# A change to a kernel

A Trainium2 kernel in Tile for eight cores. Each change is traced through the code before it is run; then its result is given, and at the end why.

## The inputs

From the reference program:

~~~python
kernel_name = 'mk_cond_resid_d4_seqx_r4_5e9815'
~~~

The reference program's inputs, by name, type and shape, before any split over the cores:

~~~text
x: bfloat16 [64, 64, 256]
cond_1024: bfloat16 [64, 256]
L0_cond_Wx: bfloat16 [256, 256]
L0_cond_Wh: bfloat16 [256, 256]
L0_cond_b: bfloat16 [256]
L1_cond_WQ_w: bfloat16 [256, 1024]
L1_cond_WQ_b: bfloat16 [1024]
L1_cond_WK_w: bfloat16 [256, 1024]
L1_cond_WK_b: bfloat16 [1024]
L1_cond_WV_w: bfloat16 [256, 1024]
L1_cond_WV_b: bfloat16 [1024]
L1_cond_WO_w: bfloat16 [1024, 256]
L1_cond_WO_b: bfloat16 [256]
L2_cond_Wx: bfloat16 [256, 1024]
L2_cond_Wh: bfloat16 [256, 1024]
L2_cond_b: bfloat16 [1024]
L3_cond_Wx: bfloat16 [256, 256]
L3_cond_Wh: bfloat16 [256, 256]
L3_cond_b: bfloat16 [256]
~~~

## The kernel

This version passes the check below. Lines that stand in the diff are not repeated here, as marked.

~~~python
from concourse import mybir
from concourse.masks import make_identity
F = mybir.dt.float32
B = mybir.dt.bfloat16
AF = mybir.ActivationFunctionType
OP = mybir.AluOpType
AX = mybir.AxisListType
T = 64
# ... lines 9 to 18 stand in the diff
def kernel(tc, ins, outs):
    nc = tc.nc
    pe, act, dve, pool, sp = nc.tensor, nc.scalar, nc.vector, nc.gpsimd, nc.sync
# ... lines 22 to 185 stand in the diff
                                mm(ps[:, cc_, 0:wd], w[:, k, c * 128:(c + 1) * 128], X1[:, k, ta:tb, :])
                        yield
                        for cc_ in range(2):
                            c = c2 * 2 + cc_
# ... lines 190 to 340 stand in the diff
                R = slice(0, nt * NB)
                X4 = wk.tile([128, 2, TB, NB], B, name="X4")[:, :, 0:nt, :]
                dve.tensor_tensor(X4, X3[:, :, t0:t1, :], H3[:, :, t0:t1, :], OP.add)
                px = pa.tile([128, 2, 128], B, name="pxo", tag="at")
                for c in range(2):
                    pe.transpose(px[R, c, :], X4[:, c, :, :].rearrange("p t n -> p (t n)"), I[:])
# ... lines 347 to 387 stand in the diff
                    s3i += 1
                nstep = 1 if t < 48 else 2
                if t == T - 1:
                    nstep = len(l3q)
                for _ in range(nstep):
                    if l3q:
                        l3_step(l3q.pop(0))
                        l3done += 1
# ... lines 396 to 409 stand in the diff
~~~

## The check

Each version is built for the chip and then run in the instruction-level simulator with its race detector on. The run must end, and the outputs must be finite and agree with the reference within bounds. A version can fail by a data race, a semaphore race, a deadlock, NaN or inf, wrong values, a read of memory that it has not written, or a refusal by the build. The simulator fills memory that was never written with NaN and refuses most reads of bytes that still belong to an earlier tile. Tile gives a tile its slot at its first write; tiles of one tag take their slots in the order in which the code first writes them, while other ready work may be reordered; a deadlock over slots is found when the kernel is built.

## Change 1, to the kernel above

~~~diff
--- before.py
+++ after.py
@@ -9,10 +9,10 @@
 NB = 8
 TB = 16
 NBLK = T // TB
-CB = TB * NB
 ABLK = [(0, 8), (8, 16), (16, 32), (32, 48), (48, 64)]
-OBLK = [(0, 16), (16, 32), (32, 48), (48, 56), (56, 60), (60, 64)]
+OBLK = [(0, 16), (16, 32), (32, 48), (48, 56), (56, 60), (60, 62), (62, 63), (63, 64)]
 S3 = [0, 8, 16, 24, 32, 40, 48, 52, 56, 58, 60, 61, 62, 63, 64]
+LEAD = 33
 def input_shard_spec():
     s = ("core_a", "core_b", "hbm")
     return {"x": (s, None, None), "cond_1024": (s, None)}
@@ -22,164 +22,185 @@
     out = outs[0]
     def mm(o, l, r, start=False):
         return pe.matmul(o, l, r, start=start, stop=True, skip_group_check=True)
+    def tn(ap):
+        return ap.rearrange("p c (t n) -> p c t n", n=NB)
     with (
         tc.tile_pool(name="cst", bufs=1) as cst,
         tc.tile_pool(name="wk", bufs=2) as wk,
         tc.psum_pool(name="pp", bufs=1) as pp,
-        tc.psum_pool(name="pa", bufs=2) as pa,
+        tc.psum_pool(name="pa", bufs=3) as pa,
     ):
         every = [cst.tile([128, 8, 256], B, name=f"every{b}") for b in range(len(OBLK))]
-        with tc.collective(replica_groups=[list(range(8))], shared_outs=[e[0:(b - a) * NB] for e, (a, b) in zip(every, OBLK)], sems=len(OBLK)) as cc:
+        with tc.collective(replica_groups=[list(range(8))], shared_outs=[e[0:(b - a) * NB] for e, (a, b) in zip(every, OBLK)],
+                           sems=len(OBLK)) as cc:
+            brow = cst.tile([128, 128], B, name="brow")
+            crow = cst.tile([128, 256], B, name="crow")
+            dve.memset(brow[:], 0.0)
+            dve.memset(crow[:], 0.0)
+            warm = cst.tile([128, 1], F, name="warm")
+            dve.memset(warm[:], 0.0)
             xr = cst.tile([128, NBLK, 256], B, name="xr")
             xv = ins["x"].rearrange("n (b t) d -> b t n d", b=NBLK)
-            for b in range(NBLK):
-                for tt in range(TB):
-                    pass
-            for b in range(NBLK):
+            def xload(b):
                 sp.dma_start(out=xr[:, b, :], in_=xv[b])
             def wload(eng, name, k, m):
                 w = cst.tile([128, k, m], B, name="w_" + name)
                 eng.dma_start(out=w[:], in_=ins[name].rearrange("(k p) m -> p k m", p=128))
                 return w
-            brow = cst.tile([128, 128], B, name="brow")
-            crow = cst.tile([128, 256], B, name="crow")
-            pool.memset(brow[:], 0.0)
-            pool.memset(crow[:], 0.0)
             boff = {}
             o = 0
-            W0x = wload(act, "L0_cond_Wx", 2, 256)
-            W0h = wload(act, "L0_cond_Wh", 2, 256)
             for nm, n in [("L0_cond_b", 2), ("L1_cond_WQ_b", 8), ("L1_cond_WK_b", 8), ("L1_cond_WV_b", 8),
                           ("L1_cond_WO_b", 2), ("L2_cond_b", 8), ("L3_cond_b", 2)]:
                 boff[nm] = o
-                sp.dma_start(out=brow[o:o + n, :], in_=ins[nm].rearrange("(c p) -> c p", p=128))
+                pool.dma_start(out=brow[o:o + n, :], in_=ins[nm].rearrange("(c p) -> c p", p=128))
                 o += n
-            sp.dma_start(out=crow[0:8, :], in_=ins["cond_1024"][:, :])
-            WK = wload(act, "L1_cond_WK_w", 2, 1024)
-            WQ = wload(sp, "L1_cond_WQ_w", 2, 1024)
-            WV = wload(act, "L1_cond_WV_w", 2, 1024)
+            xload(0)
+            W0x = wload(act, "L0_cond_Wx", 2, 256)
+            act.dma_start(out=crow[0:8, :], in_=ins["cond_1024"][:, :])
+            W0h = wload(sp, "L0_cond_Wh", 2, 256)
+            act.activation(warm[:], warm[:], AF.Sigmoid)
+            WK = wload(sp, "L1_cond_WK_w", 2, 1024)
+            WQ = wload(act, "L1_cond_WQ_w", 2, 1024)
+            xload(1)
+            WV = wload(sp, "L1_cond_WV_w", 2, 1024)
             WO = wload(sp, "L1_cond_WO_w", 8, 256)
             W2x = wload(sp, "L2_cond_Wx", 2, 1024)
-            W2h = wload(act, "L2_cond_Wh", 2, 1024)
+            W2h = wload(sp, "L2_cond_Wh", 2, 1024)
+            xload(2)
+            xload(3)
             W3x = wload(sp, "L3_cond_Wx", 2, 256)
-            W3h = wload(act, "L3_cond_Wh", 2, 256)
+            W3h = wload(sp, "L3_cond_Wh", 2, 256)
             I = cst.tile([128, 128], B, name="I")
             make_identity(nc, I[:])
             E2 = cst.tile([128, 2], B, name="E2")
             pool.memset(E2[:], 0.0)
             pool.memset(E2[0:64, 0:1], 0.125)
             pool.memset(E2[64:128, 1:2], 0.125)
-            maskf = cst.tile([128, 8], F, name="maskf")
             mt = cst.tile([128, TB, 8], F, name="mt")
             pool.memset(mt[:], 0.0)
             pool.affine_select(out=mt[:], in_=mt[:], compare_op=OP.not_equal, fill=1.0, base=0,
                                pattern=[[-8, TB], [-1, 8]], channel_multiplier=1)
-            dve.tensor_reduce(maskf[:], mt[:].rearrange("p t n -> p n t"), AX.X, OP.max)
+            maskf = cst.tile([128, 8], F, name="maskf")
+            Kb = cst.tile([128, 8, T + 2, NB], B, name="Kb")
+            pool.memset(Kb[:, :, 0, :], 0.0)
+            pool.memset(Kb[:, :, T + 1, :], 0.0)
+            avx = cst.tile([128, 8 * 130], B, name="avx")
+            pool.memset(avx[:], 0.0)
+            pbuf = [cst.tile([128, 128], B, name=f"pbuf{i}") for i in range(2)]
+            for q in pbuf:
+                pool.memset(q[:], 0.0)
+            D0 = [cst.tile([128, 16, 2], F, name=f"D0{i}") for i in range(2)]
+            for d in D0:
+                pool.memset(d[:], 0.0)
             Sel = cst.tile([128, 24, 2, 64], B, name="Sel")
             pool.memset(Sel[:], 0.0)
             pool.affine_select(out=Sel[:], in_=Sel[:], compare_op=OP.not_equal, fill=1.0, base=0,
                                pattern=[[-2, 24], [-1, 2], [0, 64]], channel_multiplier=1)
-            pbuf = [cst.tile([128, 128], B, name=f"pbuf{i}") for i in range(2)]
-            for q in pbuf:
-                pool.memset(q[:], 0.0)
             xT = cst.tile([128, 2, T, NB], B, name="xT")
             bc = cst.tile([128, 40], F, name="bc")
             bcb = cst.tile([128, 40], B, name="bcb")
             cT = cst.tile([128, 2, NB], B, name="cT")
-            for b in range(NBLK):
-                px = pa.tile([128, 2, CB], B, name="px", tag="at")
+            def xtrans(b):
+                px = pa.tile([128, 2, 128], B, name="px", tag="at")
                 for c in range(2):
                     pe.transpose(px[:, c, :], xr[:, b, c * 128:(c + 1) * 128], I[:])
-                dve.tensor_copy(xT[:, :, b * TB:(b + 1) * TB, :], px[:].rearrange("p c (t n) -> p c t n", n=NB))
-                if b == 0:
-                    pb = pa.tile([128, 128], B, name="pb", tag="at")
-                    pe.transpose(pb[:], brow[:], I[:])
-                    dve.tensor_copy(bcb[:], pb[:, 0:40])
-                    dve.tensor_copy(bc[:], pb[:, 0:40])
-                    pc = pa.tile([128, 2, 128], B, name="pc", tag="at")
-                    for c in range(2):
-                        pe.transpose(pc[:, c, :], crow[:, c * 128:(c + 1) * 128], I[:])
-                    dve.tensor_copy(cT[:], pc[:, :, 0:NB])
+                dve.tensor_copy(xT[:, :, b * TB:(b + 1) * TB, :], tn(px[:]))
+            xtrans(0)
+            pc = pa.tile([128, 2, 128], B, name="pc", tag="at")
+            for c in range(2):
+                pe.transpose(pc[:, c, :], crow[:, c * 128:(c + 1) * 128], I[:])
+            dve.tensor_copy(cT[:], pc[:, :, 0:NB])
+            pb = pa.tile([128, 128], B, name="pb", tag="at")
+            pe.transpose(pb[:], brow[:], I[:])
+            dve.tensor_copy(bcb[:], pb[:, 0:40])
+            dve.tensor_copy(bc[:], pb[:, 0:40])
+            dve.tensor_reduce(maskf[:], mt[:].rearrange("p t n -> p n t"), AX.X, OP.max)
             H0 = cst.tile([128, 2, T, NB], B, name="H0")
             X1 = cst.tile([128, 2, T, NB], B, name="X1")
-            Kb = cst.tile([128, 8, T + 2, NB], B, name="Kb")
             X2 = cst.tile([128, 2, T, NB], B, name="X2")
             H2 = cst.tile([128, 2, T, NB], B, name="H2")
             X3 = cst.tile([128, 2, T, NB], B, name="X3")
             H3 = cst.tile([128, 2, T, NB], B, name="H3")
-            pool.memset(Kb[:, :, 0, :], 0.0)
-            pool.memset(Kb[:, :, T + 1, :], 0.0)
-            D0 = [cst.tile([128, 16, 2], F, name=f"D0{i}") for i in range(2)]
-            for d in D0:
-                pool.memset(d[:], 0.0)
-            HALF = 32
-            P0 = None
-            def bias_bank(P, off):
-                mm(P[:].rearrange("p c t n -> p c (t n)"), I[:],
-                   bcb[:, off:off + 2].unsqueeze(2).broadcast_to([128, 2, HALF * NB]), start=True)
-            def l0_proj(P, h, t0, t1):
+            def bcast(off, n, w):
+                return bcb[:, off:off + n].unsqueeze(2).broadcast_to([128, n, w])
+            P03 = pp.tile([128, 4, 16 * NB], F, name="P03")
+            GFO = pp.tile([128, 4, 16 * NB], F, name="GFO")
+            GI = pp.tile([128, 2, 32 * NB], F, name="GI")
+            GG = pp.tile([128, 2, 32 * NB], F, name="GG")
+            CT = pp.tile([128, 2, 64], F, name="CT")
+            mm(P03[:, 0:2, :], I[:], bcast(boff["L0_cond_b"], 2, 128), start=True)
+            mm(P03[:, 2:4, :], I[:], bcast(boff["L3_cond_b"], 2, 128))
+            def ring(P, c0, nch, size, t0, t1):
+                s = (t0 % size) * NB
+                return P[:, c0:c0 + nch, s:s + (t1 - t0) * NB]
+            def reseed(P, c0, nch, size, t0, t1, off):
+                dve.tensor_copy(ring(P, c0, nch, size, t0, t1), bcast(off, nch, (t1 - t0) * NB))
+            def proj(P, c0, size, W, col, X, t0, t1):
                 for m in range(2):
                     for k in range(2):
-                        mm(P[:, m, t0 - h * HALF:t1 - h * HALF, :], W0x[:, k, m * 128:(m + 1) * 128], xT[:, k, t0:t1, :])
-            def l0_step(P, h, t):
+                        mm(ring(P, c0 + m, 1, size, t0, t1), W[:, k, col + m * 128:col + (m + 1) * 128], X[:, k, t0:t1, :])
+            def rec(P, c0, size, W, col, Hs, t):
                 for m in range(2):
                     for k in range(2):
-                        rhs = cT[:, k, :] if t == 0 else H0[:, k, t - 1, :]
-                        mm(P[:, m, t - h * HALF, :], W0h[:, k, m * 128:(m + 1) * 128], rhs)
-                act.activation(H0[:, :, t, :], P[:, :, t - h * HALF, :], AF.Tanh)
+                        mm(ring(P, c0 + m, 1, size, t, t + 1), W[:, k, col + m * 128:col + (m + 1) * 128],
+                           cT[:, k, :] if t == 0 else Hs[:, k, t - 1, :])
             def l0_gen():
-                for h in range(2):
-                    P0 = pp.tile([128, 2, HALF, NB], F, name="P0")
-                    bias_bank(P0, boff["L0_cond_b"])
-                    for t0 in range(h * HALF, (h + 1) * HALF, TB):
-                        l0_proj(P0, h, t0, t0 + TB)
-                        for t in range(t0, t0 + TB):
-                            l0_step(P0, h, t)
-                            yield t
+                for t in range(T):
+                    if t % 8 == 0:
+                        if t >= 16:
+                            reseed(P03, 0, 2, 16, t, t + 8, boff["L0_cond_b"])
+                        proj(P03, 0, 16, W0x, 0, xT, t, t + 8)
+                    rec(P03, 0, 16, W0h, 0, H0, t)
+                    act.activation(H0[:, :, t, :], ring(P03, 0, 2, 16, t, t + 1), AF.Tanh)
+                    yield t
             l0 = l0_gen()
             l0_done = [-1]
             def l0_until(t):
                 while l0_done[0] < min(t, T - 1):
                     l0_done[0] = next(l0)
             akx = cst.tile([128, 8, NB, 2], B, name="akx")
-            avx = cst.tile([128, 8, NB, 16], B, name="avx")
             Y = cst.tile([128, 256], B, name="Y")
-            pool.memset(akx[:], 0.0)
-            pool.memset(avx[:], 0.0)
-            for (w, bo, kind) in [(WK, boff["L1_cond_WK_b"], 0), (WV, boff["L1_cond_WV_b"], 1)]:
+            def a_setup_k():
                 pk = pa.tile([128, 8, NB], F, name="pk", tag="at")
+                mm(pk[:], I[:], bcast(boff["L1_cond_WK_b"], 8, NB), start=True)
                 for c in range(8):
                     for k in range(2):
-                        mm(pk[:, c, :], w[:, k, c * 128:(c + 1) * 128], cT[:, k, :], start=(k == 0))
+                        mm(pk[:, c, :], WK[:, k, c * 128:(c + 1) * 128], cT[:, k, :])
+                dve.tensor_tensor(akx[:].rearrange("p c n g -> p (c n) g"),
+                                  pk[:].rearrange("p c n -> p (c n)").unsqueeze(2).broadcast_to([128, 64, 2]),
+                                  E2[:].unsqueeze(1).broadcast_to([128, 64, 2]), OP.mult)
+            def a_setup_v():
+                pk = pa.tile([128, 8, NB], F, name="pk", tag="at")
+                mm(pk[:], I[:], bcast(boff["L1_cond_WV_b"], 8, NB), start=True)
                 for c in range(8):
-                    for g in range(2):
-                        sl = slice(g * 64, (g + 1) * 64)
-                        if kind == 0:
-                            dst = akx[sl, c, :, g]
-                        else:
-                            dst = avx[sl, c, :, 2 * c + g]
-                        dve.tensor_scalar(dst, pk[sl, c, :], bc[sl, bo + c:bo + c + 1], 0.125 if kind == 0 else 1.0, OP.add, OP.mult)
-            py = pa.tile([128, 256], F, name="py", tag="at")
-            for c in range(8):
-                mm(py[:], avx[:, c, :, :], WO[:, c, :], start=(c == 0))
-            dve.tensor_copy(Y[:], py[:])
+                    for k in range(2):
+                        mm(pk[:, c, :], WV[:, k, c * 128:(c + 1) * 128], cT[:, k, :])
+                for g in range(2):
+                    q = slice(g * 64, (g + 1) * 64)
+                    dst = avx[q, :].rearrange("p (c x) -> p c x", x=130)[:, :, 0:128].rearrange("p c (n h) -> p c n h", h=16)[:, :, :, g]
+                    dve.tensor_copy(dst, pk[q])
+                py = pa.tile([128, 256], F, name="py", tag="at")
+                for c in range(8):
+                    mm(py[:], avx[:, c * 128:(c + 1) * 128], WO[:, c, :], start=(c == 0))
+                dve.tensor_copy(Y[:], py[:])
             def attn_block(b):
                 t0, t1 = ABLK[b]
                 nt = t1 - t0
                 CB = nt * NB
+                R = slice(0, CB)
                 k0 = 0 if b == 0 else t0 + 1
                 k1 = min(t1 + 1, T)
-                dve.tensor_tensor(X1[:, :, k0:k1, :], xT[:, :, k0:k1, :], H0[:, :, k0:k1, :], OP.add)
-                yield
-                Qt = wk.tile([128, 8, TB * NB], B, name="Q")
-                Q = Qt[:, :, 0:CB]
                 kw = (k1 - k0) * NB
                 hv = pool if b >= 2 else dve
+                dve.tensor_tensor(X1[:, :, k0:k1, :], xT[:, :, k0:k1, :], H0[:, :, k0:k1, :], OP.add)
+                yield
+                Q = wk.tile([128, 8, TB * NB], B, name="Q")[:, :, R]
+                prod = wk.tile([128, 3, 8, TB * NB], B, name="prod")[:, :, :, R]
                 for c2 in range(4):
+                    s2 = slice(2 * c2, 2 * c2 + 2)
                     for nm, w, bo, ta, tb, wd in [("psk", WK, "L1_cond_WK_b", k0, k1, kw), ("psq", WQ, "L1_cond_WQ_b", t0, t1, CB)]:
                         ps = pa.tile([128, 2, 256], F, name=nm, tag="at")
-                        o = boff[bo] + 2 * c2
-                        mm(ps[:, :, 0:wd], I[:], bcb[:, o:o + 2].unsqueeze(2).broadcast_to([128, 2, wd]), start=True)
+                        mm(ps[:, :, 0:wd], I[:], bcast(boff[bo] + 2 * c2, 2, wd), start=True)
                         for cc_ in range(2):
                             c = c2 * 2 + cc_
                             for k in range(2):
@@ -190,151 +211,139 @@
                             dst = Kb[:, c, k0 + 1:k1 + 1, :] if nm == "psk" else Q[:, c, :].rearrange("p (t n) -> p t n", n=NB)
                             act.activation(dst, ps[:, cc_, 0:wd].rearrange("p (t n) -> p t n", n=NB), AF.Copy)
                         yield
-                prod = wk.tile([128, 3, 8, TB * NB], B, name="prod")[:, :, :, 0:CB]
+                    for j in range(3):
+                        hv.tensor_tensor(tn(prod[:, j, s2, :]), tn(Q[:, s2, :]), Kb[:, s2, t0 + j:t1 + j, :], OP.mult)
+                    yield
+                if b == 0:
+                    a_setup_k()
                 S = pa.tile([128, 512], F, name="S", tag="at")
-                R = slice(0, CB)
                 Sj = S[R, 0:48].rearrange("p (j h) -> p j h", j=3)
                 Sa = S[R, 64:192].rearrange("p (n h) -> p n h", n=NB)
                 first = True
-                for c2 in range(4):
+                for c in range(8):
+                    mm(Sa[:, :, 2 * c:2 * c + 2], Q[:, c, :], akx[:, c, :, :], start=first)
+                    first = False
                     for j in range(3):
-                        hv.tensor_tensor(prod[:, j, 2 * c2:2 * c2 + 2, :].rearrange("p c (t n) -> p c t n", n=NB),
-                                         Q[:, 2 * c2:2 * c2 + 2, :].rearrange("p c (t n) -> p c t n", n=NB),
-                                         Kb[:, 2 * c2:2 * c2 + 2, t0 + j:t1 + j, :], OP.mult)
+                        mm(Sj[:, j, 2 * c:2 * c + 2], prod[:, j, c, :], E2[:])
+                    if c % 2:
                         yield
-                    for cc_ in range(2):
-                        c = 2 * c2 + cc_
-                        mm(Sa[:, :, 2 * c:2 * c + 2], Q[:, c, :], akx[:, c, :, :], start=first)
-                        first = False
-                        for j in range(3):
-                            mm(Sj[:, j, 2 * c:2 * c + 2], prod[:, j, c, :], E2[:])
-                    yield
                 SS = wk.tile([128, 4, 16], F, name="SS")[R]
                 sm = wk.tile([128, NB, 16], F, name="sm")[R]
                 mk = maskf[R].unsqueeze(2).broadcast_to([CB, NB, 16])
+                dve.tensor_tensor(sm, Sa, mk, OP.mult)
                 dve.tensor_copy(SS[:, 0:3, :], Sj)
-                dve.tensor_tensor(sm[:], Sa, mk, OP.mult)
-                yield
-                dve.tensor_reduce(SS[:, 3, :], sm[:].rearrange("p n h -> p h n"), AX.X, OP.add)
+                yield
+                dve.tensor_reduce(SS[:, 3, :], sm.rearrange("p n h -> p h n"), AX.X, OP.add)
                 mx = wk.tile([128, 16], F, name="mx")[R]
-                dve.tensor_reduce(mx[:], SS[:].rearrange("p j h -> p h j"), AX.X, OP.max)
+                dve.tensor_reduce(mx, SS.rearrange("p j h -> p h j"), AX.X, OP.max)
                 yield
                 sd = wk.tile([128, 4, 16], F, name="sd")[R]
-                dve.tensor_tensor(sd[:], SS[:], mx[:].unsqueeze(1).broadcast_to([CB, 4, 16]), OP.subtract)
+                dve.tensor_tensor(sd, SS, mx.unsqueeze(1).broadcast_to([CB, 4, 16]), OP.subtract)
                 e1 = wk.tile([128, 4, 16], F, name="e1")[R]
                 e2 = wk.tile([128, 4, 16], F, name="e2")[R]
-                act.activation(e1[:], sd[:], AF.Sigmoid)
-                act.activation(e2[:], sd[:], AF.Sigmoid, scale=-1.0)
-                yield
-                dve.reciprocal(e2[:], e2[:])
-                dve.tensor_tensor(e1[:], e1[:], e2[:], OP.mult)
+                act.activation(e2, sd, AF.Sigmoid, scale=-1.0)
+                act.activation(e1, sd, AF.Sigmoid)
+                yield
+                dve.reciprocal(e2, e2)
+                dve.tensor_tensor(e1, e1, e2, OP.mult)
                 yield
                 su = wk.tile([128, 16], F, name="su")[R]
-                dve.tensor_reduce(su[:], e1[:].rearrange("p j h -> p h j"), AX.X, OP.add)
-                dve.reciprocal(su[:], su[:])
+                dve.tensor_reduce(su, e1.rearrange("p j h -> p h j"), AX.X, OP.add)
+                dve.reciprocal(su, su)
                 p = pbuf[b % 2]
-                dve.tensor_tensor(p[R, 0:64].rearrange("p (j h) -> p j h", j=4), e1[:], su[:].unsqueeze(1).broadcast_to([CB, 4, 16]), OP.mult)
-                yield
-                pax = wk.tile([128, NB, 16], B, name="pax")[R]
-                dve.tensor_tensor(pax[:], p[R, 48:64].unsqueeze(1).broadcast_to([CB, NB, 16]), mk, OP.mult)
+                dve.tensor_tensor(p[R, 0:64].rearrange("p (j h) -> p j h", j=4), e1, su.unsqueeze(1).broadcast_to([CB, 4, 16]), OP.mult)
+                yield
                 ppt = pa.tile([128, 128], B, name="ppt", tag="at")
                 pe.transpose(ppt[:, R], p[R, :], I[R, R])
                 pT = wk.tile([128, 128], B, name="pT")
                 dve.tensor_copy(pT[:, R], ppt[:, R])
-                yield
-                ppa = pa.tile([128, 128], B, name="ppa", tag="at")
-                pe.transpose(ppa[:, R], pax[:].rearrange("p n h -> p (n h)"), I[R, R])
-                PA = wk.tile([128, 128], B, name="PA")
-                dve.tensor_copy(PA[:, R], ppa[:, R])
-                yield
-                V = wk.tile([128, 3, 8, TB * NB], B, name="V")[:, :, :, 0:CB]
-                att = wk.tile([128, 8, TB * NB], B, name="att")[:, :, 0:CB]
+                pax = wk.tile([128, NB, 16], B, name="pax")[R]
+                hv.tensor_tensor(pax, p[R, 48:64].unsqueeze(1).broadcast_to([CB, NB, 16]), mk, OP.mult)
+                yield
+                V = wk.tile([128, 3, 8, TB * NB], B, name="V")[:, :, :, R]
+                att = wk.tile([128, 8, TB * NB], B, name="att")[:, :, R]
                 for c2 in range(4):
                     s2 = slice(2 * c2, 2 * c2 + 2)
                     for j in range(3):
                         pv = pa.tile([128, 2, 128], F, name="pv", tag="at")
                         for cc_ in range(2):
                             c = 2 * c2 + cc_
-                            mm(pv[:, cc_, 0:CB], Sel[:, j * 8 + c, :, :].rearrange("p g d -> p (g d)"), pT[:, R], start=(cc_ == 0))
-                        dve.tensor_tensor(V[:, j, s2, :].rearrange("p c (t n) -> p c t n", n=NB),
-                                          pv[:, :, 0:CB].rearrange("p c (t n) -> p c t n", n=NB),
-                                          Kb[:, s2, t0 + j:t1 + j, :], OP.mult)
+                            mm(pv[:, cc_, R], Sel[:, j * 8 + c, :, :].rearrange("p g d -> p (g d)"), pT[:, R], start=(cc_ == 0))
+                        dve.tensor_tensor(tn(V[:, j, s2, :]), tn(pv[:, :, R]), Kb[:, s2, t0 + j:t1 + j, :], OP.mult)
                         if j == 1:
                             hv.tensor_tensor(att[:, s2, :], V[:, 0, s2, :], V[:, 1, s2, :], OP.add)
                         if j == 2:
                             hv.tensor_tensor(att[:, s2, :], att[:, s2, :], V[:, 2, s2, :], OP.add)
                         yield
+                if b == 0:
+                    a_setup_v()
+                ppa = pa.tile([128, 128], B, name="ppa", tag="at")
+                pe.transpose(ppa[:, R], pax.rearrange("p n h -> p (n h)"), I[R, R])
+                PA = wk.tile([128, 128], B, name="PA")
+                dve.tensor_copy(PA[:, R], ppa[:, R])
+                yield
                 po = pa.tile([128, 2, 128], F, name="po", tag="at")
+                mm(po[:, :, R], I[:], bcast(boff["L1_cond_WO_b"], 2, CB), start=True)
                 for m in range(2):
-                    mm(po[:, m, R], Y[:, m * 128:(m + 1) * 128], PA[:, R], start=(m == 0))
+                    mm(po[:, m, R], Y[:, m * 128:(m + 1) * 128], PA[:, R])
                 for c in range(8):
                     for m in range(2):
                         mm(po[:, m, R], WO[:, c, m * 128:(m + 1) * 128], att[:, c, :])
                     if c % 2 == 1:
                         yield
-                for m in range(2):
-                    ob = boff["L1_cond_WO_b"] + m
-                    dve.scalar_tensor_tensor(X2[:, m, t0:t1, :], po[:, m, R].rearrange("p (t n) -> p t n", n=NB), bc[:, ob:ob + 1],
-                                             X1[:, m, t0:t1, :], OP.add, OP.add)
-                yield
-            G = {}
+                dve.tensor_tensor(X2[:, :, t0:t1, :], tn(po[:, :, R]), X1[:, :, t0:t1, :], OP.add)
+                yield
+            BL2 = boff["L2_cond_b"]
             state = {}
-            def l2_proj(b):
-                t0, t1 = ABLK[b]
-                h = t0 // HALF
-                for gi, g in [(1, "f"), (0, "i"), (3, "g"), (2, "o")]:
-                    if t0 % HALF == 0:
-                        G[g] = pp.tile([128, 2, HALF, NB], F, name="G" + g)
-                        bias_bank(G[g], boff["L2_cond_b"] + 2 * gi)
-                    for m in range(2):
-                        for k in range(2):
-                            col = gi * 256 + m * 128
-                            mm(G[g][:, m, t0 - h * HALF:t1 - h * HALF, :], W2x[:, k, col:col + 128], X2[:, k, t0:t1, :])
+            def l2_unit(u):
+                t0, t1 = 8 * u, 8 * u + 8
+                if u == 0:
+                    mm(GFO[:], I[:], bcast(BL2 + 2, 4, 128), start=True)
+                    mm(GI[:], I[:], bcast(BL2 + 0, 2, 256), start=True)
+                    mm(GG[:], I[:], bcast(BL2 + 6, 2, 256), start=True)
+                if u >= 2:
+                    reseed(GFO, 0, 4, 16, t0, t1, BL2 + 2)
+                if u >= 4:
+                    reseed(GI, 0, 2, 32, t0, t1, BL2 + 0)
+                    reseed(GG, 0, 2, 32, t0, t1, BL2 + 6)
+                yield
+                for P, c0, size, gi in [(GFO, 0, 16, 1), (GI, 0, 32, 0), (GG, 0, 32, 3), (GFO, 2, 16, 2)]:
+                    proj(P, c0, size, W2x, gi * 256, X2, t0, t1)
                     yield
+            def un(ap):
+                return ap.rearrange("p (c n) -> p c n", c=2)
             def l2_step(t):
-                tl = t % HALF
-                gs = {}
                 D = D0[t % 2]
                 D1 = wk.tile([128, 16, 2], F, name="D1")
                 gf = wk.tile([128, 2, 8], F, name="gf")
                 go = wk.tile([128, 2, 8], F, name="go")
-                dst = {"f": (gf[:], AF.Sigmoid), "i": (D[:, :, 1].rearrange("p (c n) -> p c n", c=2), AF.Sigmoid),
-                       "g": (D1[:, :, 0].rearrange("p (c n) -> p c n", c=2), AF.Tanh), "o": (go[:], AF.Sigmoid)}
-                for gi, g in [(1, "f"), (0, "i"), (3, "g"), (2, "o")]:
-                    for m in range(2):
-                        for k in range(2):
-                            col = gi * 256 + m * 128
-                            rhs = cT[:, k, :] if t == 0 else H2[:, k, t - 1, :]
-                            mm(G[g][:, m, tl, :], W2h[:, k, col:col + 128], rhs)
-                    d, fn = dst[g]
-                    act.activation(d, G[g][:, :, tl, :], fn)
-                    if g == "f":
-                        if t == 0:
-                            dve.memset(D1[:, :, 1], 0.0)
-                        else:
-                            dve.tensor_tensor(D1[:, :, 1], gf[:].rearrange("p c n -> p (c n)"), state["c"][:, :, 1], OP.mult)
-                c = wk.tile([128, 16, 2], F, name="c")
-                dve.tensor_tensor_scan(c[:].rearrange("p u s -> p (u s)"), D[:].rearrange("p u s -> p (u s)"),
+                c_new = CT[:, t % 2, 0:32].rearrange("p (u s) -> p u s", s=2)
+                c_old = CT[:, (t + 1) % 2, 0:32].rearrange("p (u s) -> p u s", s=2)
+                tcn = CT[:, t % 2, 32:48]
+                rec(GFO, 0, 16, W2h, 256, H2, t)
+                act.activation(gf[:], ring(GFO, 0, 2, 16, t, t + 1), AF.Sigmoid)
+                if t == 0:
+                    dve.memset(D1[:, :, 1], 0.0)
+                else:
+                    dve.tensor_tensor(D1[:, :, 1], gf[:].rearrange("p c n -> p (c n)"), c_old[:, :, 1], OP.mult)
+                rec(GI, 0, 32, W2h, 0, H2, t)
+                act.activation(un(D[:, :, 1]), ring(GI, 0, 2, 32, t, t + 1), AF.Sigmoid)
+                rec(GG, 0, 32, W2h, 768, H2, t)
+                act.activation(un(D1[:, :, 0]), ring(GG, 0, 2, 32, t, t + 1), AF.Tanh)
+                rec(GFO, 2, 16, W2h, 512, H2, t)
+                act.activation(go[:], ring(GFO, 2, 2, 16, t, t + 1), AF.Sigmoid)
+                dve.tensor_tensor_scan(CT[:, t % 2, 0:32], D[:].rearrange("p u s -> p (u s)"),
                                        D1[:].rearrange("p u s -> p (u s)"), 0.0, OP.mult, OP.add)
-                state["c"] = c
-                tcn = wk.tile([128, 2, 8], F, name="tcn")
-                act.activation(tcn[:], c[:, :, 1].rearrange("p (c n) -> p c n", c=2), AF.Tanh)
-                dve.tensor_tensor(H2[:, :, t, :], go[:], tcn[:], OP.mult)
+                act.activation(tcn, c_new[:, :, 1], AF.Tanh)
+                dve.tensor_tensor(H2[:, :, t, :], go[:], un(tcn), OP.mult)
             def l3_proj(t0, t1):
-                if t0 % HALF == 0:
-                    G["3"] = pp.tile([128, 2, HALF, NB], F, name="P3")
-                    bias_bank(G["3"], boff["L3_cond_b"])
-                h = t0 // HALF
                 dve.tensor_tensor(X3[:, :, t0:t1, :], X2[:, :, t0:t1, :], H2[:, :, t0:t1, :], OP.add)
-                for m in range(2):
-                    for k in range(2):
-                        mm(G["3"][:, m, t0 - h * HALF:t1 - h * HALF, :], W3x[:, k, m * 128:(m + 1) * 128], X3[:, k, t0:t1, :])
+                if t0 >= 16:
+                    reseed(P03, 2, 2, 16, t0, t1, boff["L3_cond_b"])
+                proj(P03, 2, 16, W3x, 0, X3, t0, t1)
             def l3_step(t):
-                for m in range(2):
-                    for k in range(2):
-                        rhs = cT[:, k, :] if t == 0 else H3[:, k, t - 1, :]
-                        mm(G["3"][:, m, t % HALF, :], W3h[:, k, m * 128:(m + 1) * 128], rhs)
-                act.activation(H3[:, :, t, :], G["3"][:, :, t % HALF, :], AF.Tanh)
+                rec(P03, 2, 16, W3h, 0, H3, t)
+                act.activation(H3[:, :, t, :], ring(P03, 2, 2, 16, t, t + 1), AF.Tanh)
             def out_block(b):
                 t0, t1 = OBLK[b]
                 nt = t1 - t0
@@ -347,41 +356,50 @@
                 xo = wk.tile([128, 256], B, name="xo")
                 dve.tensor_copy(xo[R], px[R].rearrange("p c f -> p (c f)"))
                 cc.remote_dma_broadcast_einops(every[b][R], xo[R], remote_sem=cc.sems[b], repeat="R p f -> S p R f")
+            step = [-1]
             def attn_all(b):
                 yield from attn_block(b)
-                while ABLK[b][0] == HALF and step[0] < HALF:
-                    yield
-                yield from l2_proj(b)
-            step = [0]
+                for u in range(ABLK[b][0] // 8, ABLK[b][1] // 8):
+                    while step[0] < 8 * u - 8:
+                        yield "wait"
+                    yield from l2_unit(u)
             def drain(g):
                 for _ in g:
                     pass
             l0_until(ABLK[0][1])
             drain(attn_all(0))
+            xtrans(1)
             l0_until(ABLK[1][1])
+            xtrans(2)
+            xtrans(3)
             def bg_gen():
                 for b in range(1, len(ABLK)):
-                    for v in attn_all(b):
+                    for v in attn_block(b):
                         yield b
                     yield b
-            NP = 62
+            units = list(range(ABLK[0][1] // 8, T // 8))
             bg = bg_gen()
             cur = [1]
             def pull(n):
                 for _ in range(n):
                     cur[0] = next(bg, len(ABLK))
-            done_b = 0
+            def traced(t):
+                b = next(i for i, (a, e) in enumerate(ABLK) if a <= t < e)
+                return cur[0] > b
             s3i = 0
             l3q = []
             l3done = 0
             for t in range(T):
                 step[0] = t
-                for b, (a, e) in enumerate(ABLK):
-                    if t == a and b > 0:
-                        while cur[0] <= b and cur[0] < len(ABLK):
-                            pull(1)
+                if t % 8 == 0 and t > 0:
+                    while not traced(t):
+                        pull(1)
+                if units and 8 * units[0] == t:
+                    drain(l2_unit(units.pop(0)))
                 with tc.high_priority():
                     l2_step(t)
+                while units and traced(8 * units[0]) and 8 * units[0] - 9 <= t:
+                    drain(l2_unit(units.pop(0)))
                 if t + 1 == S3[s3i + 1]:
                     l3_proj(S3[s3i], S3[s3i + 1])
                     l3q += list(range(S3[s3i], S3[s3i + 1]))
@@ -396,14 +414,16 @@
                         for b, (a, e) in enumerate(OBLK):
                             if l3done == e:
                                 out_block(b)
-                l0_until(33 + t)
-                if t < 8:
-                    pull(8)
-                else:
-                    pull(4)
+                l0_until(LEAD + t)
+                pull(8 if t < 8 else 4)
+            ov = out.rearrange("(r n) t d -> r t n d", n=NB)
+            ot = out.rearrange("(r n) t d -> t n r d", n=NB)
             for b, (a, e) in enumerate(OBLK):
                 R = slice(0, (e - a) * NB)
                 cc.wait_inc(cc.sems[b], 16, acquire=[every[b][R]])
-                ov = out.rearrange("(r n) t d -> r t n d", n=NB)
-                for r in range(8):
-                    sp.dma_start(out=ov[r, a:e], in_=every[b][R, r, :])
+                if e - a < 8:
+                    for t in range(a, e):
+                        sp.dma_start(out=ot[t], in_=every[b][(t - a) * NB:(t - a + 1) * NB, :, :])
+                else:
+                    for r in range(8):
+                        sp.dma_start(out=ov[r, a:e], in_=every[b][R, r, :])
~~~

### Trace

1. The diff, hunk by hunk.
 - Constants: `OBLK` grows from 6 to 8 entries, the last two of one step each; `LEAD = 33`; `CB` goes.
 - Pools and loads: `pa` gets 3 buffers; loads move between the sp, act and pool queues; memsets move.
 - Layer 0 and biases: `P03` holds layers 0 and 3, each as a ring of 16 steps; `reseed` writes biases with the Vector engine.
 - Attention setup: `akx` and `avx` are built differently, inside block 0.
 - Attention block: the order of `prod`, scores, `pax`, `PA` and the WO bias changes, and so does the number of `yield`s.
 - Layer 2: `GFO` (ring 16), `GI`, `GG` (ring 32), `CT` for the cell state in PSUM.
 - Driver: `bg_gen` runs `attn_block` only; units are drained separately; `traced`, `pull` and `l0_until(LEAD + t)` set the trace order.
 - Tail: small blocks are stored per step through `ot`.

2. PSUM space. `P03` and `GFO` are 4·128·4 = 2048 bytes, `GI` and `GG` 2·256·4 = 2048, and `CT` 512 bytes padded to one bank. That makes five banks; `pa` has one tag `at` with three slots of at most 2 KiB. The total is 8 banks, exactly the limit, so it fits.

3. Do reseeded biases get accumulated onto? The first `mm(P03[:, 0:2, :], ..., start=True)` clears the bank's bits and sets those of columns 0 to 255. `mm(P03[:, 2:4, :], ...)` overwrites and sets the rest. The Trainium skill's PSUM page says Vector writes leave the bits alone and that a matmul without the first flag adds where the bit is set. No later `start=True` hits these banks, so the adds land on the reseeded bias. `GFO`, `GI` and `GG` are each fully seeded at u == 0.

4. Does a ring overwrite a step still needed? `GFO` slot for unit u held steps 8u−16 to 8u−9. The drain condition `8 * units[0] - 9 <= t` comes after `l2_step(t)`, so step 8u−9 is already traced. For u = 2 this means t ≥ 7, after the last read of steps 0 to 7. Layer 0 reseeds at t = 16 steps 16 to 23, over 0 to 7, all consumed. Layer 3 pieces after 16 have at most 8 steps; the piece 16 to 24 takes slots of 0 to 8. While `l3q` holds steps, the driver takes at least one `l3_step` per t, so the queue is drained in time.

5. Bias and column matching. `GFO` channels 0 and 1 take BL2+2, +3 and column 256 (f); channels 2 and 3 take +4, +5 and column 512 (o). `GI` is offset 0, `GG` offset 6 with column 768. They match.

6. `avx` indexing. The destination is c·130 + n·16 + g, and the reader takes c·128 + n·16 + h with h = 2c + g. These are equal. `akx` multiplies K plus bias by `E2`, which is 0.125 on one half and zero on the other. It is written in full before `Sa` reads it.

7. `CT` operands. `D1[:, :, 1]` comes from `gf` in SBUF and `c_old` in PSUM, one PSUM input, as the Vector rule allows. The scan writes fp32 to PSUM; ScalarE reads and writes `CT`. For t = 0 a memset replaces `c_old`. Legal on both engines.

8. Collective and tail. `OBLK` and `sems=len(OBLK)` are both 8. `every[7]` holds 8 rows, and `ot[63]` is n r d, matching `[8, 8, 256]`. `l3done == e` meets 62, 63 and 64 because `l3done` rises by one.

9. Does attention ever read `H0` ahead of its write in the trace? Block b begins with `dve.tensor_tensor(X1[:, :, k0:k1, :], xT..., H0[:, :, k0:k1, :], OP.add)`. It reads up to step k1−1: 16, 32, 48 and 63 for blocks 1 to 4. The write is `act.activation(H0[:, :, t, :], ...)` in `l0_gen`, driven only by `l0_until`. Tile orders accesses from the order of the code, so a read traced before its writer gets no wait on it.

10. Yields per block: 1 after `X1`; per `c2`, two for each of psk and psq plus one after `prod`, so 20; 4 in the score loop; 6 from `SS` to `pax`; 12 for `V`; 1 for `PA`; 4 in the `po` loop; 1 after `X2`. That is 49, plus `yield b` in `bg_gen` gives 50. So pull 51 opens block 2, pull 101 block 3 and pull 151 block 4.

11. Pull counts. Steps 0 to 7 pull 8 each: 64. Block 2 opens in t = 6, with `H0` traced to 39, and needs 32: fine. Steps 8 to 15 bring 96. At t = 16, `while not traced(16)` needs `cur[0] > 2`, so it pulls to 101. `H0` stands at 33 + 15 = 48, and block 3 needs exactly 48: fine, with nothing spare.

12. On to block 4. The end of t = 16 gives 105; the end of t = 27 gives 105 + 44 = 149. At t = 24 `traced(24)` is already true, so nothing extra is pulled. At t = 28 `l0_until(LEAD + t)` brings `H0` to 61, then `pull(4)` runs pulls 150 to 153. Pull 151 traces `X1[:, :, 49:64, :]`, reading `H0` steps 62 and 63. Those are written only by `l0_until` at t = 29 and t = 30.

13. Could something else have filled those bytes? `H0` is a `cst` tile with one buffer, no memset touches it, and no other line calls `l0_until` in the loop. The old generator also put the `l2_proj` yields and a hold at step 32 into the background, which delayed block 4; the new `bg_gen` drops them. The question closes on an unwritten read.

14. Forecast: steps 62 and 63 of `H0` are read before any write, on every schedule, since the later write is ordered after the read. The simulator holds NaN there, and the NaN would go on into `X1`, but the read of unwritten memory comes first. Nothing else found competes.

Verdict before the run: it reads memory that it has not written, or goes out of bounds (chance of passing: 5 in 100).

### Result

The version read memory that it had not written, or went out of bounds.

~~~text
concourse.bass_interp.WorkerFailure: Worker process crashed during simulation: 2 (exit code 1), 7 (exit code 1)
Worker 2 raised RuntimeError: Attempt to read data for sbuf tensor H0_207 (id: 43) accessed memory that's partially uninitialized
(The other workers' errors are in this exception's `raised`, and on stderr.)
~~~

## Trying a fix

Step 12 found this fault. Worker 2's `H0_207` is the tile `H0`, partially uninitialized because pull 151, at t = 28, reads it up to step 63 while `l0_until(61)` has filled it only to 61. Calling `l0_until(ABLK[b][1])` before each background block supplies the order for any pull count.

~~~diff
--- before.py
+++ after.py
@@ -375,4 +375,5 @@
             def bg_gen():
                 for b in range(1, len(ABLK)):
+                    l0_until(ABLK[b][1])
                     for v in attn_block(b):
                         yield b
~~~

Block b reads `H0` up to min(t1, 63), which is exactly what the added call traces. Blocks 1 to 3 already had enough, so only steps 62 and 63 move ahead of block 4. Layer 0 uses no `at` slot, its ring reads each step right after its matmuls, and no space changes. The main risk is a second fault in the `CT` operands, the reseeded rings or the one-step tail that this crash hid. Chance of passing: 88 in 100.

The patched version passed the check.

The run confirms that `H0` is filled before each background block reads it, and that no second fault stops the patched version in the simulator; it was not run on a chip. The patch cures the fault. It gives up no part of the change: only layer 0 steps 62 and 63 are traced earlier, ahead of block 4. The `CT`, ring and tail hunks were never tested alone.

## Why change 1 failed

The rule comes from the code of the programming layer: Tile orders accesses by the order in which the code traces them, so a read traced before its writer gets no wait on that writer.

In the older kernel `while ABLK[b][0] == HALF and step[0] < HALF` held the generator in block 3 until step 32, when all of `H0` was traced. A chip would be harmed too (not run): the write follows the read, so `X1` at steps 62 and 63 would use stale bytes.

The trace in hindsight. The forecast before the first run was right, by the real cause. Steps 9 to 13 decided it. Recounted, the yields are 1 + 20 + 4 + 6 + 12 + 1 + 4 + 1 = 49, plus one in `bg_gen`, and the pull totals 64, 96, 101, 105 and 149 stand. The margins for blocks 1, 2 and 3 (33 against 16, 39 against 32, 48 against 48) also hold.

The old attention block has 57 yields, the four of `l2_proj` make 61, and `yield b` makes 62, against 50 now. What delayed block 4 was the greater number of yields and the hold. The forecast does not rest on this.

The result settles that the simulator stops at the read of `H0`, as step 14 said. The patched version, which differs by one line, clears the ring reuse and PSUM doubts of steps 2 to 4 in the simulator only. No step that decided the case rested on left-out lines.

To carry over. When a change alters how early a background generator is pulled, or how far the generator that it reads from has been traced, count the pulls to each block's first read and compare the highest step read with the highest step traced.
